# The suffix sums of the values for masked keys, moved from fp32 matmuls to bf16 matmuls over a three-part split of v, with new constant tiles, semaphores and a GpSimd splitting routine

A Trainium2 kernel in raw Bass, reviewed for correctness before it was run.

## The reference

~~~python
import numpy as np
import jax
import jax.numpy as jnp
def _softmax(x, axis=-1):
    return jax.nn.softmax(x, axis=axis)
def _gelu(x):
    return jax.nn.gelu(x, approximate=True)
def _silu(x):
    return jax.nn.silu(x)
def _sigmoid(x):
    return jax.nn.sigmoid(x)
def _layernorm(x, axis=-1, eps=1e-05):
    m = jnp.mean(x, axis=axis, keepdims=True)
    v = jnp.var(x, axis=axis, keepdims=True)
    return (x - m) / jnp.sqrt(v + eps)
def _scatter_add(tgt, idx, src, axis=0):
    return tgt.at[idx].add(src)
def _segment_sum(src, seg, n):
    return jax.ops.segment_sum(src, seg, n)
kernel_name = 'mk_prb_d1_jaxref_r8_5bf8eb'
def setup_inputs(seed: int=0):
    np.random.seed(seed)
    _w = jnp.asarray
    def _L0_attn_setup():
        import jax, jax.numpy as jnp
        import numpy as np
        import math
        HIDDEN = 256
        NUM_HEADS = 16
        HEAD_SIZE = HIDDEN // NUM_HEADS
        BATCH = 2
        SEQ = 256
        key = jax.random.key(seed)
        k_x, k_wq, k_bq, k_wo, k_bo = jax.random.split(key, 5)
        scale_in = 1.0 / math.sqrt(HIDDEN)
        return {'x': jax.random.normal(k_x, (BATCH, SEQ, HIDDEN), dtype=jnp.float32), 'Wqkv': jax.random.normal(k_wq, (HIDDEN, 3 * HIDDEN), dtype=jnp.float32) * scale_in, 'bqkv': jax.random.normal(k_bq, (3 * HIDDEN,), dtype=jnp.float32) * 0.01, 'Wo': jax.random.normal(k_wo, (HIDDEN, HIDDEN), dtype=jnp.float32) * scale_in, 'bo': jax.random.normal(k_bo, (HIDDEN,), dtype=jnp.float32) * 0.01}
    _L0_attn_in = _L0_attn_setup()
    def _L0_ffn_setup():
        import jax, jax.numpy as jnp
        import numpy as np
        _FP8_DTYPE = jnp.float8_e4m3fn
        _FP8_MAX = 448.0
        key = jax.random.key(seed)
        k_x, k_w = jax.random.split(key)
        B, S, IN, OUT = (2, 1024, 256, 256)
        x = jax.random.normal(k_x, (B, S, IN), dtype=jnp.float32)
        w_f32 = jax.random.normal(k_w, (OUT, IN), dtype=jnp.float32) * 0.02
        weight = w_f32.astype(_FP8_DTYPE)
        weight_scale = jnp.asarray(1.5, dtype=jnp.float32)
        input_scale = jnp.asarray(0.75, dtype=jnp.bfloat16)
        return {'x': x, 'weight': weight, 'weight_scale': weight_scale, 'input_scale': input_scale}
    _L0_ffn_in = _L0_ffn_setup()
    _d = {'L0_attn_x': _L0_attn_in['x'], 'L0_attn_Wqkv': _L0_attn_in['Wqkv'], 'L0_attn_bqkv': _L0_attn_in['bqkv'], 'L0_attn_Wo': _L0_attn_in['Wo'], 'L0_attn_bo': _L0_attn_in['bo'], 'L0_ffn_weight': _L0_ffn_in['weight'], 'L0_ffn_weight_scale': _L0_ffn_in['weight_scale'], 'L0_ffn_input_scale': _L0_ffn_in['input_scale']}
    _x0 = _d['L0_attn_x']
    _d['L0_attn_x'] = jax.random.normal(jax.random.fold_in(jax.random.key(seed), 1), (8, 256, 256), dtype=_x0.dtype)
    del _x0
    return _d
def reference(L0_attn_x, L0_attn_Wqkv, L0_attn_bqkv, L0_attn_Wo, L0_attn_bo, L0_ffn_weight, L0_ffn_weight_scale, L0_ffn_input_scale):
    def _L0_attn_ref(x, Wqkv, bqkv, Wo, bo):
        import jax, jax.numpy as jnp
        import numpy as np
        import math
        HIDDEN = 256
        NUM_HEADS = 16
        HEAD_SIZE = HIDDEN // NUM_HEADS
        BATCH = 2
        SEQ = 256
        b, s, _ = x.shape
        kqv = x @ Wqkv + bqkv
        kqv = kqv.reshape(b, s, 3, NUM_HEADS, HEAD_SIZE)
        q = kqv[:, :, 0]
        k = kqv[:, :, 1]
        v = kqv[:, :, 2]
        scores = jnp.einsum('bsnh,btnh->bnst', k, q) / math.sqrt(HEAD_SIZE)
        ones = jnp.ones_like(scores)
        scores = jnp.triu(scores) + -10000.0 * jnp.tril(ones, k=-1)
        attn = jax.nn.softmax(scores, axis=2)
        out = jnp.einsum('bnkq,bknh->bqnh', attn, v)
        out = out.reshape(b, s, NUM_HEADS * HEAD_SIZE)
        return out @ Wo + bo
    def _L0_ffn_ref(x, weight, weight_scale, input_scale):
        import jax, jax.numpy as jnp
        import numpy as np
        _FP8_DTYPE = jnp.float8_e4m3fn
        _FP8_MAX = 448.0
        orig_dtype = x.dtype
        w = weight.astype(orig_dtype) * weight_scale.astype(orig_dtype)
        s_f32 = input_scale.astype(jnp.float32)
        x_scaled = x.astype(jnp.float32) / s_f32
        x_fp8 = jnp.clip(x_scaled, -_FP8_MAX, _FP8_MAX).astype(_FP8_DTYPE)
        x_qdq = x_fp8.astype(orig_dtype) * s_f32.astype(orig_dtype)
        return jnp.einsum('bsi,oi->bso', x_qdq, w)
    x = L0_attn_x
    xn = _layernorm(x, axis=-1)
    x = x + _L0_attn_ref(xn, L0_attn_Wqkv, L0_attn_bqkv, L0_attn_Wo, L0_attn_bo) + _L0_ffn_ref(xn, L0_ffn_weight, L0_ffn_weight_scale, L0_ffn_input_scale)
    return x
_drawn_inputs = setup_inputs
def setup_inputs(seed=0):
    import zlib
    import numpy as np
    out = dict(_drawn_inputs(seed))
    spreads = {}
    factors = {'L0_attn_bqkv': 5.51, 'L0_attn_bo': 6.672}
    for name, (base, spread) in spreads.items():
        noise = np.random.default_rng([zlib.crc32(name.encode()), seed]).standard_normal(out[name].shape)
        drawn = base * np.exp(spread * noise) if base else spread * noise
        out[name] = jnp.asarray(drawn.astype(out[name].dtype))
    for name, factor in factors.items():
        out[name] = (out[name] * factor).astype(out[name].dtype)
    return out
~~~

## The kernel before

This version passed the check below.

Parts that the change does not touch are left out, as marked.

~~~python
from contextlib import ExitStack
import concourse.bass as bass
from concourse import mybir
ALU = mybir.AluOpType
ACT = mybir.ActivationFunctionType
AX_X = mybir.AxisListType.X
BF16 = mybir.dt.bfloat16
FP16 = mybir.dt.float16
F32 = mybir.dt.float32
I32 = mybir.dt.int32
U8 = mybir.dt.uint8
U16 = mybir.dt.uint16
P = 128
B = 8
S = 256
D = 256
H = 16
HD = D // H
TB = S // P
KT = D // P
HALF = H // 2
SLOTS = 6
EPS = 1e-5
SCALE = HD ** -0.5
MASKED = -10000.0 / SCALE
FP8_MAX = 448.0
PARTS = 3
Q_ROWS = (0, 0, 1, 0, 1, 2)
K_ROWS = (0, 1, 0, 2, 1, 0)
BLOCKS = len(Q_ROWS)
PROD = HD * BLOCKS
STACKS = 3
FIXED_ROWS = 32
ROW_MAX = PROD
ROW_MASK = PROD + PARTS
MB = 5
MASK_ROWS = -(-P // MB)
K_SOFT = PROD + PARTS
K_MAX = ROW_MASK + MASK_ROWS
G = 2.0 ** 24
MASK_C = 16.0
NVC = HD + 1
USES = {
# ... lines 44 to 46 left out
EARLY = B - 2
USES_BEFORE = {"A": [("k", 0), ("k", 1)], "B": [("xT", 0), ("q", 0), ("xT", 1), ("q", 1), ("v", 0)]}
FIRST, LAST = -1, B + 1
# ... lines 50 to 64 left out
        at = [who for who, _ in uses].index(name)
        if at:
            return uses[at - 1][0], self.n + uses[at - 1][1]
        for back in range(1, self.like - FIRST + 1):
            uses = Step(self.n - back).uses(bank)
            if uses:
                return uses[-1][0], self.n - back + uses[-1][1]
        return USES_BEFORE[bank][-1]
def all_steps(eng, run):
    for n in range(FIRST, LAST + 1):
        run(Step(n))
def wait(eng, sem, value):
    if value > 0:
        eng.wait_ge(sem, value)
def build(nc, x, wqkv, bqkv, wo, bo, w8, w8_scale, in_scale, out):
    ctx = ExitStack()
    with ctx:
        def sb(name, shape, dt=F32):
            return ctx.enter_context(nc.sbuf_tensor(name, shape, dt))
        def psum(name, shape, dt=F32):
            return ctx.enter_context(nc.psum_tensor(name, shape, dt))
        def sem(name):
            return ctx.enter_context(nc.semaphore(name))
        ident = sb("ident", [P, P])
        ident_bf = sb("ident_bf", [P, P], BF16)
        later = sb("later", [P, P])
        ones = sb("ones", [P, P])
        fixed_q = sb("fixed_q", [FIXED_ROWS, TB, P], BF16)
        fixed_k = sb("fixed_k", [FIXED_ROWS, TB, P], BF16)
        neg_floor = sb("neg_floor", [P, TB, HALF])
        wqkv_sb = sb("wqkv_sb", [P, KT, 3 * D])
        wqk_sb = sb("wqk_sb", [P, KT, 2 * D])
        wo_sb = sb("wo_sb", [P, KT, D])
        bqk_row = sb("bqk_row", [2 * KT, P])
        bqk_ordered = sb("bqk_ordered", [2 * KT, P])
        bqk_col = sb("bqk_col", [P, 2 * KT])
        bv_all = sb("bv_all", [P, D])
        bo_all = sb("bo_all", [P, D])
        bv_T = sb("bv_T", [P, KT, P])
        out_bias = sb("out_bias", [P, D])
        w8_raw = sb("w8_raw", [P, KT, D], U8)
        w8_wide = sb("w8_wide", [P, KT, D], U16)
        w8_mag = sb("w8_mag", [P, KT, D], U16)
        w8_sign = sb("w8_sign", [P, KT, D], U16)
        w8_bits = sb("w8_bits", [P, KT, D], U16)
        w8_bf = sb("w8_bf", [P, KT, D], BF16)
        w8T = sb("w8T", [P, KT, D], BF16)
        in_scale_bf = sb("in_scale_bf", [P, 1], BF16)
        in_scale_f = sb("in_scale_f", [P, 1])
        w8_scale_f = sb("w8_scale_f", [P, 1])
        inv_in_scale = sb("inv_in_scale", [P, 1])
        ffn_scale = sb("ffn_scale", [P, 1])
        NT = B * TB
        x_all = sb("x_all", [P, NT, D])
        stats = sb("stats", [P, NT, 6])
        mean_var = sb("mean_var", [P, NT, 2])
        var_eps = sb("var_eps", [P, NT])
        std = sb("std", [P, NT])
        rstd0 = sb("rstd0", [P, NT])
        rstd_sq = sb("rstd_sq", [P, NT])
        rstd_e = sb("rstd_e", [P, NT])
        rstd_f = sb("rstd_f", [P, NT])
        rstd = sb("rstd", [P, NT])
        xn = sb("xn", [P, 2, TB, D])
        xT = sb("xT", [P, 2, KT, S])
        x_over = sb("x_over", [P, KT, S])
        x_clip = sb("x_clip", [P, 2, KT, S])
        x_exp = sb("x_exp", [P, KT, S])
        x_big = sb("x_big", [P, 2, KT, S])
        x_sum = sb("x_sum", [P, KT, S])
        xq = sb("xq", [P, 2, KT, S], BF16)
        parts = {qk: sb(f"{qk}_parts", [P, 2, PARTS, KT, S], BF16) for qk in "qk"}
        rest = {qk: sb(f"{qk}_rest", [P, KT, S]) for qk in "qk"}
        q_stack = sb("q_stack", [P, STACKS, H, S], BF16)
        k_stack = sb("k_stack", [P, STACKS, H, S], BF16)
        v_sb = sb("v_sb", [P, 2, TB, H, 32])
        row_max = sb("row_max", [P, 2, TB, HALF])
        neg = sb("neg", [P, 2, TB, PARTS, HALF])
        masked_keys = sb("masked_keys", [P, TB])
        row_number = sb("row_number", [P, 1])
        e_arg = sb("e_arg", [P, 2, TB, HALF])
        e_sb = sb("e_sb", [P, 2, TB, H])
        max_rows = sb("max_rows", [PARTS * HALF, 2, S], BF16)
        probs = sb("probs", [P, SLOTS, 1024])
        o_raw = sb("o_raw", [P, 2, 2, S])
        o_masked = sb("o_masked", [P, TB, H, NVC])
        o_sum = sb("o_sum", [P, 2, H, NVC])
        o_den = sb("o_den", [P, 2, H])
        o_tok = sb("o_tok", [P, 2, TB, P])
        oT = sb("oT", [P, 2, KT, S])
        xb = sb("xb", [P, TB, D])
        y1 = sb("y1", [P, 2, TB, D])
        y = sb("y", [P, 2, TB, D])
        ps1 = psum("ps1", [P, 1024])
        ps2 = psum("ps2", [P, 1024])
        pso = psum("pso", [P, 2, 2, S])
        bank = {"A": psum("bankA", [P, 512]), "B": psum("bankB", [P, 512])}
        x_landed = [sem(f"x{g}_landed") for g in range(3)]
        w_landed, bqk_landed, ffn_landed = sem("w_landed"), sem("bqk_landed"), sem("ffn_landed")
        wv_landed, proj_landed = sem("wv_landed"), sem("proj_landed")
        floor_ready = sem("floor_ready")
        const_ready, pool_chain = sem("const_ready"), sem("pool_chain")
        w_ordered = sem("w_ordered")
        init_dve = sem("init_dve")
        bqk_ready, bqk_mm, bqk_col_ready = sem("bqk_ready"), sem("bqk_mm"), sem("bqk_col_ready")
        v_ones_ready = sem("v_ones_ready")
        bias_mm, bv_T_ready, out_bias_ready = sem("bias_mm"), sem("bv_T_ready"), sem("out_bias_ready")
        std_ready = sem("std_ready")
        dve_chain, w8_mm, w8T_ready = sem("dve_chain"), sem("w8_mm"), sem("w8T_ready")
        w8_ready = sem("w8_ready")
        xn_ready, xT_mm, xT_ready = sem("xn_ready"), sem("xT_mm"), sem("xT_ready")
        q_mm, k_mm, v_mm = sem("q_mm"), sem("k_mm"), sem("v_mm")
        part1_ready, rest_ready = sem("part1_ready"), sem("rest_ready")
        part2_ready, split_ready = sem("part2_ready"), sem("split_ready")
        stack_landed = [sem(f"stack{i}_landed") for i in range(STACKS)]
        v_ready = sem("v_ready")
        ph1_mm, max_done = sem("ph1_mm"), sem("max_done")
        neg_step, max_mm, max_rows_ready = sem("neg_step"), sem("max_mm"), sem("max_rows_ready")
        max_landed = [sem(f"max_landed{h}") for h in range(2)]
        e_ready = sem("e_ready")
        causal_part = sem("causal_part")
        ph2_mm, exp_done, causal_done, pv_mm = sem("ph2_mm"), sem("exp_done"), sem("causal_done"), sem("pv_mm")
        o_raw_ready, o_mm, suffix_mm = sem("o_raw_ready"), sem("o_mm"), sem("suffix_mm")
        masked_ready, norm_step = sem("masked_ready"), sem("norm_step")
        oT_mm, oT_ready = sem("oT_mm"), sem("oT_ready")
        quant_dve, quant_pool = sem("quant_dve"), sem("quant_pool")
        ffn_mm, xb_ready, y1_ready = sem("ffn_mm"), sem("xb_ready"), sem("y1_ready")
        proj_mm, y_ready = sem("proj_mm"), sem("y_ready")
        out_landed = [sem(f"out_landed{p}") for p in range(2)]
        read = {"xT": (xT_ready, 1, 1), "q": (rest_ready, 2, 1), "k": (rest_ready, 2, 2),
                "v": (v_ready, 1, 1), "max_h0": (max_rows_ready, 2, 1), "max_h1": (max_rows_ready, 2, 2),
                "suffix": (masked_ready, 2, 2),
                "o0": (norm_step, 6, 1), "o1": (norm_step, 6, 4),
                "norm_o0": (oT_ready, 2, 1), "norm_o1": (oT_ready, 2, 2),
                "ffn": (y1_ready, 1, 1), "proj": (y_ready, 1, 1)}
        FIXED_DMAS = 2
        BLOCK_DMAS = 2 * BLOCKS
        WARM_UP = 18
        NEG = 4
        CONSTS = 3
        X_GROUPS = ((0, TB), (TB, 2 * TB), (2 * TB, B * TB))
        def stack_full(b):
            turns = b // STACKS
            return 16 * (FIXED_DMAS + BLOCK_DMAS * (turns + 1) + turns)
        def split(eng, b, par, qk):
# ... lines 210 to 214 left out
            for k in range(KT):
                ins = eng.tensor_tensor(pt[:, par, 2, k], r[:, k], pt[:, par, 1, k], ALU.subtract)
            ins.then_inc(split_ready, 1)
        def upper(words):
            return words.bitcast(BF16)[..., 1::2]
        def neg_cols(half, t):
            return upper(neg[:, half, t].rearrange("p r h -> p (r h)"))
        x_tok = x.rearrange("b (t p) d -> p (b t) d", p=P)
        block = ctx.enter_context(nc.Block())
        @block.sync
        def _(sp):
# ... lines 226 to 228 left out
            def fixed_in_stack(i):
                for dst, rows in ((k_stack, fixed_k), (q_stack, fixed_q)):
                    sp.dma_start(dst[ROW_MAX:ROW_MAX + FIXED_ROWS, i],
                                 rows[:].rearrange("r t p -> r (t p)").unsqueeze(1).to_broadcast([FIXED_ROWS, H, S])
                                 ).then_inc(stack_landed[i], 16)
# ... lines 234 to 237 left out
            sp.dma_start(wqkv_sb[:, :, 0:2 * D], w_in[:, :, 0:2 * D]).then_inc(w_landed, 16)
            b_in = bqkv[0:2 * D].rearrange("(j h o d) -> j h o d", j=2, o=2, d=HD)
            for odd in range(2):
                sp.dma_start(bqk_row[2 * odd:2 * odd + 2, :].rearrange("j (h d) -> j h d", d=HD),
                             b_in[:, :, odd]).then_inc(bqk_landed, 16)
            load_x(1)
# ... lines 244 to 251 left out
            sp.dma_start(wo_sb[:], wo.rearrange("(k p) n -> p k n", p=P)).then_inc(proj_landed, 16)
            sp.wait_ge(const_ready, 2)
            def blocks(b, qk, part):
                stack = (q_stack, k_stack)["qk".index(qk)]
                for i, held in enumerate((Q_ROWS, K_ROWS)["qk".index(qk)]):
                    if held == part:
                        sp.dma_start(stack[i:PROD:BLOCKS, b % STACKS].rearrange("d (h o) t -> d h (o t)", o=2),
                                     parts[qk][:, b % 2, part].rearrange("p o t -> p (o t)")
                                     ).then_inc(stack_landed[b % STACKS], 16)
            def to_stack(b):
                if b >= STACKS:
                    sp.wait_ge(ph2_mm, SLOTS * (b - STACKS + 1))
                    sp.dma_start(q_stack[ROW_MAX:ROW_MASK, b % STACKS],
                                 fixed_q[0:PARTS].rearrange("r t p -> r (t p)").unsqueeze(1).to_broadcast([PARTS, H, S])
                                 ).then_inc(stack_landed[b % STACKS], 16)
                for j, qk in enumerate("qk"):
                    sp.wait_ge(part1_ready, 2 * b + j + 1)
                    blocks(b, qk, 0)
                for j, qk in enumerate("qk"):
                    sp.wait_ge(part2_ready, 2 * b + j + 1)
                    blocks(b, qk, 1)
# ... lines 273 to 283 left out
                    wait(sp, y_ready, n - 1)
                    sp.dma_start(out[n - 2].rearrange("(t p) d -> p t d", p=P),
                                 y[:, p]).then_inc(out_landed[p], 16)
                if st.does("max_h1"):
                    max_to_stack(n, p, 1)
                if st.does("xT"):
                    to_stack(n + 2)
                if st.has(1):
                    max_to_stack(n + 1, 1 - p, 0)
            fixed_in_stack(0)
            to_stack(0)
            fixed_in_stack(1)
            to_stack(1)
            fixed_in_stack(2)
            all_steps(sp, run)
            for par in range(2):
                sp.wait_ge(out_landed[par], 16 + 16 * B // 2)
        @block.gpsimd
        def _(pool):
            steps = [0]
            def link(ins):
                steps[0] += 1
                ins.then_inc(pool_chain, 1)
                pool.wait_ge(pool_chain, steps[0])
            pool.memset(ident[:], 0.0)
            pool.memset(later[:], 1.0)
            pool.memset(ones[:], 1.0)
            pool.memset(fixed_q[:], 0.0)
            link(pool.memset(fixed_k[:], 0.0))
            link(pool.affine_select(out=ident[:], in_=ident[:], compare_op=ALU.not_equal, fill=1.0,
                                    base=0, pattern=[[-1, P]], channel_multiplier=1))
            pool.tensor_copy(ident_bf[:], ident[:]).then_inc(const_ready, 1)
            link(pool.memset(fixed_k[0:PARTS], 1.0))
            link(pool.affine_select(out=fixed_q[:], in_=fixed_q[:], compare_op=ALU.is_ge, fill=G,
                                    base=MB * PARTS, pattern=[[0, TB], [1, P]], channel_multiplier=-MB))
            for j in range(MB):
                link(pool.affine_select(out=fixed_q[:], in_=fixed_q[:], compare_op=ALU.not_equal, fill=G ** -j,
                                        base=MB * PARTS - j, pattern=[[0, TB], [1, P]], channel_multiplier=-MB))
                ins = pool.affine_select(out=fixed_k[:], in_=fixed_k[:], compare_op=ALU.not_equal,
                                         fill=-MASK_C * G ** j,
                                         base=MB * PARTS - j, pattern=[[0, TB], [1, P]], channel_multiplier=-MB)
                if j < MB - 1:
                    link(ins)
            ins.then_inc(const_ready, 1)
            pool.affine_select(out=later[:], in_=later[:], compare_op=ALU.is_gt, fill=0.0,
                               base=0, pattern=[[-1, P]], channel_multiplier=1).then_inc(const_ready, 1)
            link(pool.memset(neg_floor[:], -MASKED))
            pool.affine_select(out=neg_floor[:, TB - 1], in_=neg_floor[:, TB - 1], compare_op=ALU.not_equal,
                               fill=3.0e38, base=-(P - 1), pattern=[[0, HALF]],
                               channel_multiplier=1).then_inc(floor_ready, 1)
            pool.memset(v_sb[:], 1.0).then_inc(v_ones_ready, 1)
            pool.wait_ge(floor_ready, 1)
            pool.wait_ge(v_ones_ready, 1)
            def causal(b, i):
                c = SLOTS * b + i
                wait(pool, exp_done, c + 1)
                pr = probs[:, i, :]
                if i % 3 < 2:
                    v, heads = pr.rearrange("p (h t) -> p h t", h=4)[:, :, 0:P], 4
                else:
                    v, heads = pr.rearrange("p (h t) -> p h t", h=HALF), HALF
                for lo in range(0, heads, 2):
                    ins = pool.affine_select(out=v[:, lo:lo + 2], in_=v[:, lo:lo + 2], compare_op=ALU.is_ge, fill=0.0,
                                             base=0, pattern=[[0, 2], [1, P]], channel_multiplier=-1)
                    if lo + 2 < heads:
                        ins.then_inc(causal_part, 1)
                ins.then_inc(causal_done, 1)
            def round_x(b, par):
                wait(pool, quant_dve, 4 * b + 4)
                for k in range(KT):
                    ins = pool.tensor_tensor(x_sum[:, k], x_clip[:, par, k], x_big[:, par, k], ALU.add)
                ins.then_inc(quant_pool, 1)
                wait(pool, quant_pool, 2 * b + 1)
                wait(pool, ffn_mm, b - 1)
                for k in range(KT):
                    ins = pool.tensor_tensor(xq[:, par, k], x_sum[:, k], x_big[:, par, k], ALU.subtract)
                ins.then_inc(quant_pool, 1)
            def residual(b):
                wait(pool, y1_ready, b)
                for t in range(TB):
                    ins = pool.tensor_tensor(xb[:, t], x_all[:, TB * b + t, :], out_bias[:], ALU.add)
                ins.then_inc(xb_ready, 1)
            def run(st):
                n, p = st.n, st.par
                if st.has(0):
                    causal(n, 0)
                    causal(n, 1)
                    causal(n, 2)
                if st.does("xT"):
                    split(pool, n + 2, p, "q")
                    split(pool, n + 2, p, "k")
                if st.has(0):
                    causal(n, 3)
                if st.has(1) and st.like > FIRST:
                    round_x(n + 1, 1 - p)
                if st.has(0):
                    causal(n, 4)
                if st.has(1) and st.like > 0:
                    residual(n + 1)
                if st.has(0):
                    causal(n, 5)
                if st.like == 0:
                    residual(1)
            pool.wait_ge(split_ready, 2)
# ... lines 388 to 396 left out
        def _(act):
# ... lines 398 to 416 left out
            def values_out(b, par):
                act.wait_ge(v_mm, b + 1)
                wait(act, pv_mm, SLOTS * (b - 1))
                wait(act, suffix_mm, b - 1)
                act.activation(v_sb[:, par, :, :, 0:HD], bank["B"][:].rearrange("p (t h d) -> p t h d", t=TB, h=H),
                               ACT.Copy).then_inc(v_ready, 1)
            def o_out(b, half):
                c = 2 * b + half
# ... lines 425 to 433 left out
            def max_out(b, par, half, bk):
# ... lines 435 to 441 left out
                src = bank[bk].ap() if bk else ps1[:]
                act.activation(max_rows[:, half, :], src.bitcast(BF16)[0:PARTS * HALF, 0:S],
                               ACT.Copy).then_inc(max_rows_ready, 1)
            def xT_out(b, par):
# ... lines 446 to 499 left out
            for k in range(KT):
                for o in range(2):
                    ins = act.activation(wqk_sb[:, k].rearrange("p (j o d h) -> p j o d h", j=2, o=2, d=HD)[:, :, o],
                                         wqkv_sb[:, k, 0:2 * D].rearrange("p (j h o d) -> p j o d h", j=2, o=2, d=HD)[:, :, o],
                                         ACT.Copy)
            ins.then_inc(w_ordered, 1)
# ... lines 506 to 517 left out
        def _(dve):
# ... lines 519 to 542 left out
            def normalise(b, par):
                wait(dve, xT_mm, b - 1)
                for t in range(TB):
                    i = TB * b + t
                    ins = dve.tensor_scalar(xn[:, par, t, :], x_all[:, i, :],
                                            mean_var[:, i, 0:1], rstd[:, i:i + 1],
                                            ALU.subtract, ALU.mult)
                ins.then_inc(xn_ready, 1)
            def scales():
# ... lines 552 to 575 left out
            def maxima(st, b, i):
# ... lines 577 to 579 left out
                if j == 0:
                    src, dst = ps[:].rearrange("p (h s) -> p h s", h=HALF), row_max[:, half, 0, :]
                else:
                    src, dst = ps[:].rearrange("p (h s) -> p h s", h=4), row_max[:, half, 1, 4 * j - 4:4 * j]
                dve.tensor_reduce(dst, src, AX_X, ALU.max).then_inc(max_done, 1)
            def negate_and_split(b, half):
                c = 2 * b + half
# ... lines 587 to 592 left out
                dve.wait_ge(neg_step, at + 1)
                dve.tensor_tensor(neg[:, half, :, 1, :], neg[:, half, :, 0, :], upper(neg[:, half, :, 0, :]),
                                  ALU.subtract).then_inc(neg_step, 1)
                dve.tensor_scalar(e_arg[:, half], neg[:, half, :, 0, :], MASKED, 0.0, ALU.add, ALU.min).then_inc(neg_step, 1)
                dve.wait_ge(neg_step, at + 2)
                dve.tensor_tensor(neg[:, half, :, 2, :], neg[:, half, :, 1, :], upper(neg[:, half, :, 1, :]),
                                  ALU.subtract).then_inc(neg_step, 1)
            def rest1(b, par, qk, bk):
                j = "qk".index(qk)
                dve.wait_ge(part1_ready, 2 * b + j + 1)
                wait(dve, split_ready, 2 * (b - 1) + j + 1)
                for half in range(2):
                    ins = dve.scalar_tensor_tensor(out=rest[qk][:, half, :], in0=bank[bk][:, half * S:half * S + S],
                                                   scalar=bqk_col[:, 2 * half + j:2 * half + j + 1],
                                                   in1=parts[qk][:, par, 0, half, :], op0=ALU.add, op1=ALU.subtract)
                ins.then_inc(rest_ready, 1)
            def masked_part(b, par):
                dve.wait_ge(e_ready, 2 * b + 2)
                wait(dve, norm_step, 3 * (2 * b - 1) + 1)
                dve.tensor_tensor(o_masked[:, :, :, HD], e_sb[:, par], masked_keys[:].unsqueeze(2).to_broadcast([P, TB, H]),
                                  ALU.mult).then_inc(masked_ready, 1)
                dve.wait_ge(suffix_mm, b + 1)
                dve.tensor_tensor(o_masked[:].rearrange("p t h d -> p (t h) d")[:, :, 0:HD],
                                  bank["B"][:].rearrange("p (h d) -> p h d", d=HD),
                                  e_sb[:, par].rearrange("p t h -> p (t h)").unsqueeze(2).to_broadcast([P, TB * H, HD]),
                                  ALU.mult).then_inc(masked_ready, 1)
            def sum_o(st, b, half, bk):
# ... lines 620 to 626 left out
            def divide_o(b, half):
                c = 2 * b + half
                dve.wait_ge(norm_step, 3 * c + 1)
                dve.reciprocal(o_den[:, half, :], o_sum[:, half, :, HD]).then_inc(norm_step, 1)
                dve.wait_ge(norm_step, 3 * c + 2)
                wait(dve, oT_mm, c - 1)
                dve.tensor_tensor(o_tok[:, half].rearrange("p t (h d) -> p (t h) d", d=HD), o_sum[:, half, :, 0:HD],
                                  o_den[:, half].unsqueeze(2).to_broadcast([P, H, HD]),
                                  ALU.mult).then_inc(norm_step, 1)
            def add_up(st, b, par):
# ... lines 637 to 701 left out
            for g in range(2):
# ... lines 703 to 707 left out
                if g == 0:
                    dve.wait_ge(bqk_landed, 2 * 16)
                    dve.tensor_copy(bqk_ordered[:].rearrange("m (d h) -> m d h", d=HD),
                                    bqk_row[:].rearrange("m (h d) -> m d h", d=HD)).then_inc(bqk_ready, 1)
            dve.wait_ge(bqk_mm, 1)
            dve.tensor_copy(bqk_col[:], ps1[:, 0:2 * KT]).then_inc(bqk_col_ready, 1)
# ... lines 714 to 730 left out
            variances(2)
            dve.wait_ge(const_ready, CONSTS)
            link(dve.tensor_reduce(row_number[:], later[:], AX_X, ALU.add))
            for t in range(TB):
                ins = dve.tensor_scalar(masked_keys[:, t:t + 1], row_number[:], -1.0, float(S - 1 - P * t), ALU.mult, ALU.add)
# ... lines 736 to 740 left out
        def _(pe):
# ... lines 742 to 753 left out
            def phase1(st, b, par, i):
# ... lines 755 to 764 left out
                if j == 0:
                    for h in range(HALF):
                        hh = HALF * half + h
                        mm = pe.matmul(ps[:, h * P:h * P + P], q_stack[0:K_MAX, b % STACKS, hh, 0:P],
                                       k_stack[0:K_MAX, b % STACKS, hh, 0:P], start=True, stop=True)
                else:
                    for h in range(4):
                        hh = HALF * half + 4 * (j - 1) + h
                        pe.matmul(ps[:, h * S:h * S + P], q_stack[0:PROD, b % STACKS, hh, P:S],
                                  k_stack[0:PROD, b % STACKS, hh, 0:P], start=True, stop=True)
                        mm = pe.matmul(ps[:, h * S + P:h * S + S], q_stack[0:K_MAX, b % STACKS, hh, P:S],
                                       k_stack[0:K_MAX, b % STACKS, hh, P:S], start=True, stop=True)
                mm.then_inc(ph1_mm, 1)
            def phase2(st, b, par, i):
# ... lines 779 to 790 left out
                if j < 2:
                    for h in range(4):
                        hh = HALF * half + 4 * j + h
                        mm = pe.matmul(ps[:, h * S:h * S + S], k_stack[0:K_SOFT, b % STACKS, hh, 0:P],
                                       q_stack[0:K_SOFT, b % STACKS, hh, :], start=True, stop=True)
                else:
                    for h in range(HALF):
                        hh = HALF * half + h
                        mm = pe.matmul(ps[:, h * P:h * P + P], k_stack[0:K_SOFT, b % STACKS, hh, P:S],
                                       q_stack[0:K_SOFT, b % STACKS, hh, P:S], start=True, stop=True)
                mm.then_inc(ph2_mm, 1)
            def values(st, b, par, i):
# ... lines 803 to 805 left out
                if j == 0:
                    wait(pe, o_raw_ready, 2 * (b - 1) + half + 1)
                    if half == 0:
                        pe.wait_ge(v_ready, b + 1)
                    if st.like == 0:
                        pe.wait_ge(w8T_ready, 1)
                        pe.wait_ge(out_bias_ready, 1)
                pr = probs[:, i, :]
                if j < 2:
                    for q in range(4):
                        mm = pe.matmul(pso[32 * q:32 * q + 32, half, j, :], v_sb[:, par, 0, HALF * half + 4 * j + q, :],
                                       pr[:, q * S:q * S + S], start=(j == 0), stop=False, skip_group_check=True)
                else:
                    for g in range(2):
                        for q in range(4):
                            h = 4 * g + q
                            mm = pe.matmul(pso[32 * q:32 * q + 32, half, g, P:S], v_sb[:, par, 1, HALF * half + h, :],
                                           pr[:, h * P:h * P + P], start=False, stop=True, skip_group_check=True)
                mm.then_inc(pv_mm, 1)
            def transpose_x(st, b, par):
                pe.wait_ge(xn_ready, b + 1)
                dst = take(st, "B", "xT")
                for k in range(KT):
                    for t in range(TB):
                        mm = pe.transpose(dst[:, k * S + t * P:k * S + t * P + P], xn[:, par, t, k * P:k * P + P], ident[:])
                mm.then_inc(xT_mm, 1)
            def project_qk(st, b, par, qk, bk):
                j = "qk".index(qk)
                pe.wait_ge(xT_ready, b + 1)
                dst = take(st, bk, qk)
                for m in range(KT):
                    for k in range(KT):
                        col = j * D + m * P
                        mm = pe.matmul(dst[:, m * S:m * S + S], wqk_sb[:, k, col:col + P], xT[:, par, k, :],
                                       start=(k == 0), stop=(k == KT - 1))
                mm.then_inc((q_mm, k_mm)[j], 1)
            def tokens_by(dst, lhsT, rhs):
                for t in range(TB):
                    for k in range(KT):
                        mm = pe.matmul(dst[:, t * D:t * D + D], lhsT[:, k, t * P:t * P + P], rhs[:, k, :],
                                       start=(k == 0), stop=(k == KT - 1))
                return mm
            def project_v(st, b, par):
                pe.wait_ge(xT_ready, b + 1)
                tokens_by(take(st, "B", "v"), xT[:, par], wqkv_sb[:, :, 2 * D:]).then_inc(v_mm, 1)
            def transpose_max(st, b, half, bk):
                pe.wait_ge(neg_step, NEG * (2 * b + half) + NEG)
                dst = take(st, bk, f"max_h{half}").ap().bitcast(BF16)
                for t in range(TB):
                    mm = pe.transpose(dst[0:PARTS * HALF, t * P:t * P + P],
                                      neg_cols(half, t), ident_bf[:])
                mm.then_inc(max_mm, 1)
            def suffix(st, b, par):
                pe.wait_ge(v_ready, b + 1)
                dst = take(st, "B", "suffix")
                w = H * HD
                pe.matmul(dst[:, 0:w], later[:], v_sb[:, par, 0, :, 0:HD], start=True, stop=False)
                pe.matmul(dst[:, 0:w], ones[:], v_sb[:, par, 1, :, 0:HD], start=False, stop=True)
                pe.matmul(dst[:, w:2 * w], later[:], v_sb[:, par, 1, :, 0:HD], start=True, stop=True).then_inc(suffix_mm, 1)
            def transpose_o(st, b, half, bk):
                pe.wait_ge(o_raw_ready, 2 * b + half + 1)
                dst = ps1[:, 0:512] if st.like == B else take(st, bk, f"o{half}")
                for t in range(TB):
                    for g in range(2):
                        at = (2 * t + g) * P
                        mm = pe.transpose(dst[:, at:at + P], o_raw[:, half, g, t * P:t * P + P], ident[:])
                mm.then_inc(o_mm, 1)
            def transpose_norm_o(st, b, half):
                pe.wait_ge(norm_step, 3 * (2 * b + half) + 3)
                dst = (ps1[:, 512:1024], ps2[:, 0:512])[half] if st.like == B else take(st, "A", f"norm_o{half}")
                for t in range(TB):
                    mm = pe.transpose(dst[:, t * P:t * P + P], o_tok[:, half, t, :], ident[:])
                mm.then_inc(oT_mm, 1)
            def project_o(st, b, k):
                pe.wait_ge(oT_ready, 2 * b + k + 1)
                if st.like == B:
                    dst = pso[:, 0].rearrange("p g t -> p (g t)")
                elif k == 0:
                    dst = take(st, "A", "proj")
                else:
                    dst = bank["A"]
                for t in range(TB):
                    mm = pe.matmul(dst[:, t * D:t * D + D], oT[:, 1 - st.par, k, t * P:t * P + P], wo_sb[:, k],
                                   start=(k == 0 and t == 0), stop=(k == KT - 1), skip_group_check=True)
                if k == KT - 1:
                    mm.then_inc(proj_mm, 1)
            def transpose_max_early(b):
                pe.wait_ge(neg_step, NEG * (2 * b + 1) + NEG)
                dst = ps1[:].bitcast(BF16)
                for t in range(TB):
                    mm = pe.transpose(dst[0:PARTS * HALF, t * P:t * P + P],
                                      neg_cols(1, t), ident_bf[:])
                mm.then_inc(max_mm, 1)
            def bias_product():
                pe.wait_ge(bv_T_ready, 1)
                pe.wait_ge(proj_landed, 2 * 16)
                for k in range(KT):
                    mm = pe.matmul(pso[:, 1, 0], bv_T[:, k], wo_sb[:, k], start=(k == 0), stop=(k == KT - 1))
                mm.then_inc(bias_mm, 1)
            pe.wait_ge(const_ready, 1)
            for _ in range(WARM_UP):
                pe.transpose(ps1[:, 0:P], ident[:], ident[:])
            transpose_x(None, 0, 0)
            pe.wait_ge(bqk_ready, 1)
            pe.transpose(ps1[:, 0:2 * KT], bqk_ordered[:], ident[0:2 * KT, 0:2 * KT]).then_inc(bqk_mm, 1)
            pe.wait_ge(w_ordered, 1)
            for b in range(2):
                if b > 0:
                    transpose_x(None, b, b)
                project_qk(None, b, b, "q", "B")
                project_qk(None, b, b, "k", "A")
            pe.wait_ge(wv_landed, 2 * 16)
            project_v(None, 0, 0)
            for k in range(KT):
                mm = pe.transpose(pso[:, 0, 0, k * P:k * P + P], bv_all[:, k * P:k * P + P], ident[:])
            mm.then_inc(bias_mm, 1)
            pe.wait_ge(w8_ready, 1)
            pe.wait_ge(bv_T_ready, 1)
            for k in range(KT):
                for o in range(KT):
                    mm = pe.transpose(pso[:, 0, 1].bitcast(BF16)[:, k * D + o * P:k * D + o * P + P], w8_bf[:, o, k * P:k * P + P], ident_bf[:])
            mm.then_inc(w8_mm, 1)
            pe.wait_ge(const_ready, CONSTS)
            def last_step(st):
                n, p = st.n, st.par
                before = Step(n - 1)
                project_o(before, n - 2, 0)
                values(st, n - 1, 1 - p, SLOTS - 1)
                transpose_norm_o(st, n - 1, 0)
                transpose_o(st, n - 1, 1, None)
                project_o(before, n - 2, 1)
                project_o(st, n - 1, 0)
                transpose_norm_o(st, n - 1, 1)
                project_o(st, n - 1, 1)
            def no_next_batch(st):
                n, p = st.n, st.par
                phase2(st, n, p, 0)
                phase2(st, n, p, 1)
                for j in range(SLOTS // 2, SLOTS):
                    values(st, n - 1, 1 - p, j)
                transpose_norm_o(st, n - 1, 0)
                phase2(st, n, p, 2)
                phase2(st, n, p, 3)
                values(st, n, p, 0)
                transpose_o(st, n - 1, 1, "A")
                phase2(st, n, p, 4)
                values(st, n, p, 1)
                phase2(st, n, p, 5)
                pe.wait_ge(quant_pool, 2 * n + 2)
# ... lines 955 to 1017 left out
_INS = ["L0_attn_x", "L0_attn_Wqkv", "L0_attn_bqkv", "L0_attn_Wo", "L0_attn_bo", "L0_ffn_weight",
        "L0_ffn_weight_scale", "L0_ffn_input_scale"]
def kernel(**inputs):
# ... lines 1021 to 1023 left out
    from concourse.bass_utils import run_bass_kernel_spmd as _run
    nc = _bacc.Bacc("TRN2", target_bir_lowering=False, num_devices=1)
    arrays, args = {}, []
    for name in _INS:
        a = _np.ascontiguousarray(inputs[name])
        arrays[f"in_{name}_dram"] = a
        args.append(nc.dram_tensor(f"in_{name}_dram", a.shape, _mybir.dt.from_np(a.dtype), kind="ExternalInput").ap())
    args.append(nc.dram_tensor("out_0_dram", (B, S, D), _mybir.dt.float32, kind="ExternalOutput").ap())
# ... lines 1032 to 1035 left out
~~~

## The change

The suffix sums of v, needed for the weight of masked keys, were three fp32 matmuls against `later` and `ones`. The new version writes v as three bf16 parts: the upper half-words of `v_sb` and of two fp32 remainders kept in `v_rest`. It then multiplies each part by bf16 copies of the two constant matrices. The constants are exact in bf16 and the three parts cover the 24 bits of an fp32 value, so the sums should keep their accuracy while using bf16 matmuls. GpSimd makes the remainders, and `v_rest_step` tells the tensor engine when both exist.

~~~diff
--- before.py
+++ after.py
@@ -87,9 +87,8 @@
             return ctx.enter_context(nc.semaphore(name))
         ident = sb("ident", [P, P])
         ident_bf = sb("ident_bf", [P, P], BF16)
         later = sb("later", [P, P])
-        ones = sb("ones", [P, P])
         fixed_q = sb("fixed_q", [FIXED_ROWS, TB, P], BF16)
         fixed_k = sb("fixed_k", [FIXED_ROWS, TB, P], BF16)
         neg_floor = sb("neg_floor", [P, TB, HALF])
         wqkv_sb = sb("wqkv_sb", [P, KT, 3 * D])
@@ -137,8 +136,11 @@
         rest = {qk: sb(f"{qk}_rest", [P, KT, S]) for qk in "qk"}
         q_stack = sb("q_stack", [P, STACKS, H, S], BF16)
         k_stack = sb("k_stack", [P, STACKS, H, S], BF16)
         v_sb = sb("v_sb", [P, 2, TB, H, 32])
+        v_rest = sb("v_rest", [P, 2, PARTS - 1, TB, H, HD])
+        later_bf = sb("later_bf", [P, P], BF16)
+        ones_bf = sb("ones_bf", [P, P], BF16)
         row_max = sb("row_max", [P, 2, TB, HALF])
         neg = sb("neg", [P, 2, TB, PARTS, HALF])
         masked_keys = sb("masked_keys", [P, TB])
         row_number = sb("row_number", [P, 1])
@@ -176,9 +178,10 @@
         q_mm, k_mm, v_mm = sem("q_mm"), sem("k_mm"), sem("v_mm")
         part1_ready, rest_ready = sem("part1_ready"), sem("rest_ready")
         part2_ready, split_ready = sem("part2_ready"), sem("split_ready")
         stack_landed = [sem(f"stack{i}_landed") for i in range(STACKS)]
-        v_ready = sem("v_ready")
+        v_ready, v_rest_step = sem("v_ready"), sem("v_rest_step")
+        later_ready = sem("later_ready")
         ph1_mm, max_done = sem("ph1_mm"), sem("max_done")
         neg_step, max_mm, max_rows_ready = sem("neg_step"), sem("max_mm"), sem("max_rows_ready")
         max_landed = [sem(f"max_landed{h}") for h in range(2)]
         e_ready = sem("e_ready")
@@ -306,9 +309,9 @@
                 ins.then_inc(pool_chain, 1)
                 pool.wait_ge(pool_chain, steps[0])
             pool.memset(ident[:], 0.0)
             pool.memset(later[:], 1.0)
-            pool.memset(ones[:], 1.0)
+            pool.memset(ones_bf[:], 1.0)
             pool.memset(fixed_q[:], 0.0)
             link(pool.memset(fixed_k[:], 0.0))
             link(pool.affine_select(out=ident[:], in_=ident[:], compare_op=ALU.not_equal, fill=1.0,
                                     base=0, pattern=[[-1, P]], channel_multiplier=1))
@@ -331,8 +334,10 @@
             pool.affine_select(out=neg_floor[:, TB - 1], in_=neg_floor[:, TB - 1], compare_op=ALU.not_equal,
                                fill=3.0e38, base=-(P - 1), pattern=[[0, HALF]],
                                channel_multiplier=1).then_inc(floor_ready, 1)
             pool.memset(v_sb[:], 1.0).then_inc(v_ones_ready, 1)
+            pool.wait_ge(const_ready, CONSTS)
+            pool.tensor_copy(later_bf[:], later[:]).then_inc(later_ready, 1)
             pool.wait_ge(floor_ready, 1)
             pool.wait_ge(v_ones_ready, 1)
             def causal(b, i):
                 c = SLOTS * b + i
@@ -357,8 +362,17 @@
                 wait(pool, ffn_mm, b - 1)
                 for k in range(KT):
                     ins = pool.tensor_tensor(xq[:, par, k], x_sum[:, k], x_big[:, par, k], ALU.subtract)
                 ins.then_inc(quant_pool, 1)
+            def split_v(b, par):
+                pool.wait_ge(v_ready, b + 1)
+                wait(pool, suffix_mm, b - 1)
+                whole = v_sb[:, par].rearrange("p t h d -> p (t h) d")[:, :, 0:HD]
+                for r in range(PARTS - 1):
+                    dst = v_rest[:, par, r].rearrange("p t h d -> p (t h) d")
+                    pool.tensor_tensor(dst, whole, upper(whole), ALU.subtract).then_inc(v_rest_step, 1)
+                    pool.wait_ge(v_rest_step, 2 * b + r + 1)
+                    whole = dst
             def residual(b):
                 wait(pool, y1_ready, b)
                 for t in range(TB):
                     ins = pool.tensor_tensor(xb[:, t], x_all[:, TB * b + t, :], out_bias[:], ALU.add)
@@ -858,11 +872,16 @@
             def suffix(st, b, par):
                 pe.wait_ge(v_ready, b + 1)
                 dst = take(st, "B", "suffix")
                 w = H * HD
-                pe.matmul(dst[:, 0:w], later[:], v_sb[:, par, 0, :, 0:HD], start=True, stop=False)
-                pe.matmul(dst[:, 0:w], ones[:], v_sb[:, par, 1, :, 0:HD], start=False, stop=True)
-                pe.matmul(dst[:, w:2 * w], later[:], v_sb[:, par, 1, :, 0:HD], start=True, stop=True).then_inc(suffix_mm, 1)
+                pe.wait_ge(v_rest_step, 2 * b + 2)
+                wholes = [v_sb[:, par, :, :, 0:HD]] + [v_rest[:, par, r] for r in range(PARTS - 1)]
+                for r, whole in enumerate(wholes):
+                    pe.matmul(dst[:, 0:2 * w], later_bf[:], upper(whole), start=(r == 0), stop=False, skip_group_check=True)
+                for r, whole in enumerate(wholes):
+                    mm = pe.matmul(dst[:, 0:w], ones_bf[:], upper(whole[:, 1]), start=False, stop=(r == PARTS - 1),
+                                   skip_group_check=True)
+                mm.then_inc(suffix_mm, 1)
             def transpose_o(st, b, half, bk):
                 pe.wait_ge(o_raw_ready, 2 * b + half + 1)
                 dst = ps1[:, 0:512] if st.like == B else take(st, bk, f"o{half}")
                 for t in range(TB):
@@ -924,9 +943,9 @@
             for k in range(KT):
                 for o in range(KT):
                     mm = pe.transpose(pso[:, 0, 1].bitcast(BF16)[:, k * D + o * P:k * D + o * P + P], w8_bf[:, o, k * P:k * P + P], ident_bf[:])
             mm.then_inc(w8_mm, 1)
-            pe.wait_ge(const_ready, CONSTS)
+            pe.wait_ge(later_ready, 1)
             def last_step(st):
                 n, p = st.n, st.par
                 before = Step(n - 1)
                 project_o(before, n - 2, 0)
~~~

## The check

The check is the build for the chip, then a run in the instruction-level simulator with its race detector on. The run must end, and the outputs must be finite and agree with the reference within bounds. The ways it can end:

A. it passes
B. a data race: two accesses to the same memory (SBUF, PSUM or DRAM) that nothing orders, a PSUM bank conflict among them
C. a semaphore race: a wait that different increments can meet, or an increment or clear that is not ordered with a wait and can change what the wait sees
D. deadlock or hang: instructions wait on each other for ever, whether the build finds the cycle, the simulator stops, or the run times out
E. NaN or inf turns up in an output or on the way
F. wrong values: finite, but they differ from the reference by more than the check allows
G. a read of memory that was never written or still holds another tile's data, or an access out of bounds
H. the build refuses the kernel: no space, an operand or instruction that the hardware rules do not allow, or a check of the builder such as low-precision accumulation
I. the chip stops the program with an error

## The review, before the run

**Least trusted place: `v_rest_step`.** `suffix` now runs `pe.wait_ge(v_rest_step, 2 * b + 2)`. For b = 0 that needs 2, and for b = 7 it needs 16.

The only increment in the program is in `split_v`: `pool.tensor_tensor(dst, whole, upper(whole), ALU.subtract).then_inc(v_rest_step, 1)`. Each call would give two increments, so eight calls would give 16. The numbers agree provided that `split_v` runs once per batch.

The GpSimd schedule `run(st)` is fully visible. It calls `causal`, `split(pool, n + 2, p, "q")`, `split(pool, n + 2, p, "k")`, `round_x` and `residual`. None of these is `split_v`, and `split` is the older q/k routine, which increments `split_ready`.

The omitted lines after `pool.wait_ge(split_ready, 2)` are unchanged, so they cannot call a function that this change introduces. The hunk offsets agree. The `split_v` hunk leaves the file shifted by +14, and the next hunk starts at 858 → 872, also +14. Nothing was therefore edited between the definition and `suffix`. The remaining hunks touch only tensor-engine code, and `split_v` is local to the GpSimd function.

By this count `v_rest_step` stays at 0. The tensor engine stops at its first `suffix` and never increments `suffix_mm`. `masked_part` on the vector engine then waits at `dve.wait_ge(suffix_mm, b + 1)`. Later products, `y_ready` and the final `sp.wait_ge(out_landed[par], ...)` all follow from it. The Trainium skill's "Debugging Trainium Hangs" names an unsatisfiable semaphore wait as a main cause of a hang.

`suffix` must be called for every batch, because the unchanged `masked_part` needs `suffix_mm` to reach b + 1. The wait cannot be skipped.

**Uninitialised read of `v_rest`.** Nothing writes it, but the same wait stands before the matmuls that read it, so the read should not execute.

**Constants.** `later_bf` is copied after `pool.wait_ge(const_ready, CONSTS)`. The three `const_ready` increments precede that wait on GpSimd, so it is satisfiable. The tensor engine's `pe.wait_ge(later_ready, 1)` is met by the copy and also covers the old `const_ready` wait. The `ones_bf` memset stands where the `ones` memset stood. No reference to `ones` remains in the visible code.

**Reuse of `v_rest`, if the routine ran.** It has two parities. `wait(pool, suffix_mm, b - 1)` means that the suffix of batch b − 2 is finished, which is enough. The chain between remainders waits for `2 * b + r + 1`, which is right.

**PSUM.** The first matmul has `start=True` over all 512 columns of bank B, and the other five accumulate. The Trainium skill's "PSUM — Partial Sum Buffer" says that a start clears bits over the whole 2 KiB bank. One start for both column halves is therefore better than two in one bank. Columns 256–511 get no `stop=True`, but `skip_group_check=True` is set, and the passing `pso` code already leaves columns unstopped in the same way.

**Shapes and layout.** `upper(v_sb[:, par, :, :, 0:HD])` has 2·16·16 = 512 elements, equal to `dst[:, 0:2 * w]`. `upper(whole[:, 1])` has 256. Columns run t, h, d, as `masked_part` reads them. The half-word view follows `neg_cols`.

**Numerics.** Three truncated bf16 parts carry 8 + 8 + 8 significant bits, and zeros and ones are exact. This is safe.

**Space.** `v_rest` takes 2·2·2·256·4 = 8192 bytes per partition. The two bf16 constants together replace the 512 bytes of `ones`. The total comes to about 203,000 bytes, under the roughly 208 KiB (212,992 bytes) usable.

Chances: A 2%, B 1%, C 1%, D 92%, E 0.5%, F 0.5%, G 1%, H 1.5%, I 0.5%.

Forecast: D.

## The result

The version deadlocked.

~~~text
DeadlockException: Deadlock detected!
simulate(): machine quiescent with 55 timeline(s) still parked — deadlock:
  core 0 I-1342: parked on SemWait { wait: SyncWait { sync_type: semaphore, id: 156, ant_name: Some("suffix_mm"), wait_mode: sem_ge_imm, wait_value: Some(1), wait_reg: None }, receive_overhead_ns: 7 }
  core 0 I-1344: parked on DeviceAcquire { device: Engine { engine: DVE, component: WAIT_STAGE }, role: OTHER, parts: DeviceParts { mask: 65535, mode: 0 } }
  core 0 I-1346: parked on DeviceAcquire { device: Engine { engine: DVE, component: WAIT_STAGE }, role: OTHER, parts: DeviceParts { mask: 65535, mode: 0 } }
  core 0 I-135: parked on SemWait { wait: SyncWait { sync_type: semaphore, id: 145, ant_name: Some("max_rows_ready"), wait_mode: sem_ge_imm, wait_value: Some(4), wait_reg: None }, receive_overhead_ns: 0 }
  core 0 I-2126: parked on DeviceAcquire { device: Engine { engine: PE, component: WAIT_STAGE }, role: OTHER, parts: DeviceParts { mask: 65535, mode: 0 } }
  core 0 I-2126: parked on SemWait { wait: SyncWait { sync_type: semaphore, id: 139, ant_name: Some("v_rest_step"), wait_mode: sem_ge_imm, wait_value: Some(2), wait_reg: None }, receive_overhead_ns: 29 }
  core 0 I-2127: parked on DeviceAcquire { device: Engine { engine: PE, component: WAIT_STAGE }, role: OTHER, parts: DeviceParts { mask: 65535, mode: 0 } }
  core 0 I-2128: parked on DeviceAcquire { device: Engine { engine: PE, component: WAIT_STAGE }, role: OTHER, parts: DeviceParts { mask: 65535, mode: 0 } }
  core 0 I-2129: parked on DeviceAcquire { device: Engine { engine: PE, component: WAIT_STAGE }, role: OTHER, parts: DeviceParts { mask: 65535, mode: 0 } }
  core 0 I-2130: parked on DeviceAcquire { device: Engine { engine: PE, component: WAIT_STAGE }, role: OTHER, parts: DeviceParts { mask: 65535, mode: 0 } }
  core 0 I-2131: parked on DeviceAcquire { device: Engine { engine: PE, component: WAIT_STAGE }, role: OTHER, parts: DeviceParts { mask: 65535, mode: 0 } }
  core 0 I-2133: parked on DeviceAcquire { device: Engine { engine: PE, component: WAIT_STAGE }, role: OTHER, parts: DeviceParts { mask: 65535, mode: 0 } }
  core 0 I-2134: parked on DeviceAcquire { device: Engine { engine: PE, component: WAIT_STAGE }, role: OTHER, parts: DeviceParts { mask: 65535, mode: 0 } }
  core 0 I-2139: parked on DeviceAcquire { device: Engine { engine: PE, component: WAIT_STA
~~~

## The repair

A later version passed the same check. Against the failing version:

~~~diff
--- before.py
+++ after.py
@@ -390,18 +390,20 @@
                     causal(n, 3)
                 if st.has(1) and st.like > FIRST:
                     round_x(n + 1, 1 - p)
                 if st.has(0):
                     causal(n, 4)
                 if st.has(1) and st.like > 0:
                     residual(n + 1)
                 if st.has(0):
                     causal(n, 5)
+                if st.has(1):
+                    split_v(n + 1, 1 - p)
                 if st.like == 0:
                     residual(1)
             pool.wait_ge(split_ready, 2)
             for qk in "qk":
                 split(pool, 1, 1, qk)
             round_x(0, 0)
             pool.wait_ge(out_bias_ready, 1)
             for g in range(3):
                 pool.wait_ge(x_landed[g], 16)
~~~

## Why

**The fault.** The change puts a new wait in the tensor engine's stream, in `suffix`: `pe.wait_ge(v_rest_step, 2 * b + 2)`. The only line that raises this semaphore is inside a new GpSimd function, `split_v`: `pool.tensor_tensor(dst, whole, upper(whole), ALU.subtract).then_inc(v_rest_step, 1)`. That function is defined but never called.

The GpSimd `run(st)` calls `causal`, `split`, `round_x` and `residual`, and no other GpSimd routine. A Python function that is not called emits no instructions, so the GpSimd stream holds no increment of `v_rest_step` at any place. The semaphore stays at 0.

**Code order.** In the tensor engine's `suffix`, the order is the wait on `v_ready`, `take(st, "B", "suffix")`, the wait on `v_rest_step`, six matmuls, and then `mm.then_inc(suffix_mm, 1)`. In the vector engine's `masked_part`, the order is a multiply into `o_masked[:, :, :, HD]`, then `dve.wait_ge(suffix_mm, b + 1)`, then the multiply that reads bank B. On GpSimd, `split_v`, which should answer the wait on `v_rest_step`, has no instruction.

**The message.** For b = 0 the tensor engine's wait value is 2·0 + 2 = 2. The tool shows I-2126 parked on `v_rest_step` with `wait_value: Some(2)`. The instructions listed on PE after it are parked on its wait stage.

The vector engine's wait for b = 0 is 0 + 1 = 1. The tool shows I-1342 parked on `suffix_mm` with `wait_value: Some(1)`, and I-1344 and I-1346 are queued on DVE. The vector engine waits for the tensor engine, and the tensor engine waits for an increment that does not exist. This is a missing producer, not a cycle among emitted instructions.

I-135 is parked on `max_rows_ready` at 4. At two increments per batch, 4 is the second half of batch 1. Its increment comes after a tensor-engine transpose, so the stop of that engine is the likely reason. The line that issues this wait is left out above, and the message is cut short, so this link is not proved.

**The repair.** Two lines are added to `run(st)`: `if st.has(1):` and `split_v(n + 1, 1 - p)`. The call emits two increments for each batch. After batch b the count is 2b + 2, exactly what `suffix` waits for, and it ends at 16 after eight batches.

The call also does work the matmuls need: it fills `v_rest`, which nothing else writes. The repair is therefore a cure. Removing the wait instead would have let the matmuls read `v_rest` unwritten (not run).

The guard appears to limit the call to steps that have a batch n + 1. The definition of `has` is left out. Its use beside `round_x(n + 1, 1 - p)` suggests that step −1 serves batch 0: that call has the extra test `st.like > FIRST`, and batch 0 has its `round_x(0, 0)` outside the schedule, while the new call has no such test.

The other lines of the repair's hunk are context. `later_bf`, `ones_bf`, `later_ready`, the single `start` in bank B and the bf16 views are unchanged in the passing version, so none of them caused the deadlock.

**Not settled.** The evidence does not show whether the call's position at the end of the step is the only one that works, nor what it costs in time.

## On a chip

The fault would also stop a chip: the program has no instruction that raises `v_rest_step`, so the tensor engine would wait for ever and the outputs that depend on it would not be written. This rests on the code and on the Trainium skill's "Debugging Trainium Hangs", which lists unsatisfiable semaphore waits as a cause of hangs; by that page the execute would time out, reported as `NRT_TIMEOUT` or status 1204. No chip run is shown.

## The review in hindsight

The review was right, in both letter and cause. The deciding step was to ask whether the function that holds the only increment is ever called, after the counts inside it had already matched: "The numbers agree provided that `split_v` runs once per batch."

It then listed the calls in the visible `run(st)` and dealt with the left-out GpSimd lines by a sound argument. They are outside the change, so they cannot call a function the change introduces. The hunk offsets, +14 on both sides, confirm that the change edits nothing between the definition and `suffix`.

It also named the second waiter, `dve.wait_ge(suffix_mm, b + 1)`, which the tool shows at value 1. It showed that `suffix` cannot be skipped, because `masked_part` needs it for every batch.

Its findings on the single `start` in bank B, the shapes, the numerics and the space are consistent with the later run, which passed with those lines unchanged. No real flaw is found in it.

## What to carry to other kernels

When a change adds a semaphore, matching increments per call against waits per trip is only half of the count; also find the call in the engine's schedule, for every batch. A producer written as a nested Python function emits nothing until it is called, so a function that appears only in its own definition leaves parked any wait that needs its increments. If the same function is the only writer of a buffer that the waiter reads, the call has to be added rather than the wait removed.
